# A change to a kernel

A Trainium2 kernel in raw Bass. Each change is traced through the code before it is run; then its result is given, and at the end why.

## The inputs

From the reference program:

~~~python
kernel_name = 'mk_conv_seq_d1_conv_nchw256_136b67'
_drawn_inputs = setup_inputs
def setup_inputs(seed: int = 0):
    np.random.seed(seed)
    _w = jnp.asarray
    def _rec_inputs():
        import jax
        import jax.numpy as jnp
        _gk = jax.random.key(seed)
        x = -0.0002928 + 1 * jax.random.normal(jax.random.fold_in(_gk, 1), (4, 256, 64, 64), jnp.float32)
        return x
    x = _rec_inputs()
    def _L0_conv_setup():
        import jax, jax.numpy as jnp
        import numpy as np
        B, C, H, W = (4, 256, 64, 64)
        CK = C // 8
        key = jax.random.key(seed)
        ks = jax.random.split(key, 9)
        s = 0.02
        return {'x': jax.random.normal(ks[0], (B, C, H, W), dtype=jnp.float32), 'Wq': jax.random.normal(ks[1], (CK, C), dtype=jnp.float32) * s, 'bq': jnp.zeros((CK,), dtype=jnp.float32), 'Wk': jax.random.normal(ks[2], (CK, C), dtype=jnp.float32) * s, 'bk': jnp.zeros((CK,), dtype=jnp.float32), 'Wv': jax.random.normal(ks[3], (C, C), dtype=jnp.float32) * s, 'bv': jnp.zeros((C,), dtype=jnp.float32), 'gamma': jnp.asarray(0.01, dtype=jnp.float32), 'Wf': jax.random.normal(ks[4], (C, 2 * C), dtype=jnp.float32) * s, 'bf': jnp.zeros((C,), dtype=jnp.float32)}
    _L0_conv_all = _L0_conv_setup()
    _L0_conv_in = {k: v for k, v in _L0_conv_all.items() if k in ('Wq', 'bq', 'Wk', 'bk', 'Wv', 'bv', 'gamma', 'Wf', 'bf', )}
    del _L0_conv_all
    return {
        "x": x,
        "L0_conv_Wq": _L0_conv_in["Wq"],
        "L0_conv_bq": _L0_conv_in["bq"],
        "L0_conv_Wk": _L0_conv_in["Wk"],
        "L0_conv_bk": _L0_conv_in["bk"],
        "L0_conv_Wv": _L0_conv_in["Wv"],
        "L0_conv_bv": _L0_conv_in["bv"],
        "L0_conv_gamma": _L0_conv_in["gamma"],
        "L0_conv_Wf": _L0_conv_in["Wf"],
        "L0_conv_bf": _L0_conv_in["bf"],
    }
def setup_inputs(seed=0):
    import zlib
    import numpy as np
    out = dict(_drawn_inputs(seed))
    spreads = {'L0_conv_bq': (0.0, 2.0),
     'L0_conv_bk': (0.0, 2.0),
     'L0_conv_bv': (0.0, 2.0),
     'L0_conv_bf': (0.0, 0.1)}
    factors = {'L0_conv_Wq': 25.934, 'L0_conv_Wk': 25.584, 'L0_conv_Wv': 25.517}
    for name, (base, spread) in spreads.items():
        noise = np.random.default_rng([zlib.crc32(name.encode()), seed]).standard_normal(out[name].shape)
        drawn = base * np.exp(spread * noise) if base else spread * noise
        out[name] = jnp.asarray(drawn.astype(out[name].dtype))
    for name, factor in factors.items():
        out[name] = (out[name] * factor).astype(out[name].dtype)
    return out
~~~

## The kernel

This version passes the check below.

~~~python
import concourse.bass as bass
from concourse import mybir
from contextlib import ExitStack
F32 = mybir.dt.float32
F32R = mybir.dt.float32r
ALU = mybir.AluOpType
ACT = mybir.ActivationFunctionType
AX_X = mybir.AxisListType.X
P = 128
W = 512
def attention_conv(nc, x, wkqT, wv, wf1T, wf2T, vectors, out):
    IMAGES, C_IN, N = x.shape
    CK = wkqT.shape[1] // 2
    VECTORS = vectors.shape[1]
    KT = C_IN // P
    CHUNKS = N // W
    JT = N // P
    PAIRS = JT // 2
    QT = W // P
    JC = W // P
    MAXMM = QT * CHUNKS
    R3 = 3 * CK
    RM = R3 + 2
    SCALE = float(CK) ** -0.5
    LAST = CHUNKS - 1
    PB = 4
    FIN_SLOT = 11
    IP = 4
    assert C_IN == KT * P == 2 * P and R3 == 96 and CHUNKS == 8 and PAIRS == 16
    x_v = x.rearrange("b (k p) n -> b p k n", p=P)
    out_v = out.rearrange("b (k p) n -> b p k n", p=P)
    with ExitStack() as ctx:
        def sb(name, shape, dt):
            return ctx.enter_context(nc.sbuf_tensor(name, shape, dt))
        def sem(name):
            return ctx.enter_context(nc.semaphore(name))
        keys = sb("keys", [RM, N], F32R)
        queries = sb("queries", [RM, N], F32R)
        q_stat = sb("q_stat", [R3, W], F32R)
        val_hi = sb("val_hi", [P, JT, C_IN], F32R)
        val_lo = sb("val_lo", [P, JT, C_IN], F32R)
        conv = sb("conv", [P, KT, N], F32)
        xf = sb("xf", [P, 2, KT, W], F32)
        probs = sb("probs", [P, PB, 2, W], F32)
        hi = sb("hi", [P, 2, 2, W], F32R)
        lo = sb("lo", [P, 2, 2, W], F32R)
        acc = sb("acc", [P, 2, W], F32)
        acc_sum = sb("acc_sum", [P, W], F32)
        acc_hi = sb("acc_hi", [P, W], F32R)
        acc_lo = sb("acc_lo", [P, W], F32R)
        o_raw = sb("o_raw", [P, KT, W], F32)
        part_max = sb("part_max", [P, QT, CHUNKS], F32)
        cols = sb("cols", [P, QT, RM], F32R)
        inv_sum = sb("inv_sum", [P, W], F32)
        neg_max = sb("neg_max", [P, QT, 1], F32)
        wvf_hi = sb("wvf_hi", [P, KT, C_IN], F32R)
        wvf_lo = sb("wvf_lo", [P, KT, C_IN], F32R)
        wf2_hi = sb("wf2_hi", [P, KT, C_IN], F32R)
        wf2_lo = sb("wf2_lo", [P, KT, C_IN], F32R)
        wkq_hi = sb("wkq_hi", [P, KT, 4, CK], F32R)
        wkq_lo = sb("wkq_lo", [P, KT, 4, CK], F32R)
        kq = sb("kq", [P, W], F32R)
        place_k = sb("place_k", [P, R3], F32R)
        place_q = sb("place_q", [P, R3], F32R)
        ident = sb("ident", [P, P], F32R)
        ones = sb("ones", [P, P], F32R)
        vec = sb("vec", [P, VECTORS], F32)
        bv_c, bf_c, gam = vec[:, 0:KT], vec[:, KT:2 * KT], vec[:, 2 * KT:2 * KT + 1]
        bkq = vec[:, 2 * KT + 1:2 * KT + 2]
        bias = sb("bias", [P, KT], F32)
        raw = conv[:, 0, :]
        wv_raw = raw[:, 0:512].rearrange("p (k n) -> p k n", k=KT)
        wf1_raw = raw[:, 512:1024].rearrange("p (k n) -> p k n", k=KT)
        wf2_raw = raw[:, 1024:1536].rearrange("p (k n) -> p k n", k=KT)
        wkq_raw = raw[:, 1536:1536 + KT * 2 * CK].rearrange("p (k n) -> p k n", k=KT)
        id_raw = raw[:, 1792:1920]
        ps_s = ctx.enter_context(nc.psum_tensor("ps_s", [P, 4, W], F32))
        ps_m = ctx.enter_context(nc.psum_tensor("ps_m", [P, 2, W], F32))
        ps_o = ctx.enter_context(nc.psum_tensor("ps_o", [P, KT, W], F32))
        wkq_loaded, wvf_loaded, wf2_loaded = sem("wkq_loaded"), sem("wvf_loaded"), sem("wf2_loaded")
        vec_loaded = sem("vec_loaded")
        id_zeroed = sem("id_zeroed")
        id_made = sem("id_made")
        wkq_hi_done, wf2_hi_done = sem("wkq_hi_done"), sem("wf2_hi_done")
        wkq_split, wf2_split = sem("wkq_split"), sem("wf2_split")
        w_split = sem("w_split")
        wvf_ready = sem("wvf_ready")
        wvf_hi_done = sem("wvf_hi_done")
        consts_done = sem("consts_done")
        x_loaded = [sem(f"x_loaded{i}") for i in range(2)]
        x_hi_done = sem("x_hi_done")
        x_split = sem("x_split")
        kq_ready, kq_hi_done, kq_split = sem("kq_ready"), sem("kq_hi_done"), sem("kq_split")
        k_placed, q_placed, k_out, q_out = sem("k_placed"), sem("q_placed"), sem("k_out"), sem("q_out")
        conv_ready, conv_done = sem("conv_ready"), sem("conv_done")
        v_ready, v_hi_done, v_free = sem("v_ready"), sem("v_hi_done"), sem("v_free")
        q_stat_ready = sem("q_stat_ready")
        m_ready, m_free = sem("m_ready"), sem("m_free")
        neg_max_done, cols_hi_done, cols_ready = sem("neg_max_done"), sem("cols_hi_done"), sem("cols_ready")
        rows_ready, max_rows_copied = sem("rows_ready"), sem("max_rows_copied")
        s_ready, probs_done, exp_done = sem("s_ready"), sem("probs_done"), sem("exp_done")
        p_hi_done, p_lo_done, pv_done = sem("p_hi_done"), sem("p_lo_done"), sem("pv_done")
        acc_done, acc_folded = sem("acc_done"), sem("acc_folded")
        acc_hi_done, acc_lo_done = sem("acc_hi_done"), sem("acc_lo_done")
        sums0_ready = sem("sums0_ready")
        sums_ready, inv_done, last_sums_copied = sem("sums_ready"), sem("inv_done"), sem("last_sums_copied")
        o_copied0, o_copied1, o_raw_free = sem("o_copied0"), sem("o_copied1"), sem("o_raw_free")
        o_scaled, finished = sem("o_scaled"), sem("finished")
        stored = [sem(f"stored{i}") for i in range(CHUNKS)]
        def span(n):
            return bass.ds(n * W, W)
        def snap(eng, value):
            return value if isinstance(value, int) else eng.snap(value)
        def images(eng, project, attend, finish_last):
            def project_image(b, first):
                project(b, 0, 0, None if first else 0, False)
                project(b, 0, 1, None if first else 1, False)
                with eng.Fori(1, CHUNKS // 2 - 1) as c2:
                    project(b, c2, 0, None, False)
                    project(b, c2, 1, None, False)
                project(b, CHUNKS // 2 - 1, 0, None, False)
                project(b, CHUNKS // 2 - 1, 1, None, True)
            def attend_image(b, last_image):
                attend(b, 0, True, False, last_image)
                with eng.Fori(1, LAST) as n:
                    attend(b, n, False, False, last_image)
                attend(b, LAST, False, True, last_image)
            project_image(0, True)
            with eng.Fori(0, IMAGES - 1) as b:
                attend_image(b, False)
                project_image(b + 1, False)
            attend_image(IMAGES - 1, True)
            finish_last(IMAGES * CHUNKS)
        block = ctx.enter_context(nc.Block())
        @block.sync
        def _(sp):
            def load(b, c):
                sp.dma_start(xf[:, c % 2], x_v[bass.ds(b, 1), :, :, c * W:(c + 1) * W].rearrange(
                    "b p k n -> p (b k) n")).then_inc(x_loaded[c % 2], 16)
            def store(b, n):
                sp.wait_ge(finished, b * CHUNKS + (n + 2))
                sp.dma_start(out_v[bass.ds(b, 1), :, :, n * W:(n + 1) * W].rearrange("b p k n -> p (b k) n"),
                             conv[:, :, n * W:(n + 1) * W]).then_inc(stored[n], 16)
            for c in range(CHUNKS):
                if c >= 2:
                    sp.wait_ge(x_split, c - 1)
                load(0, c)
                if c == 0:
                    sp.dma_start(vec[:], vectors).then_inc(vec_loaded, 16)
            with sp.Fori(0, IMAGES - 1) as b:
                stores = {0: (0, 1), 2: range(2, LAST), LAST: (LAST,)}
                for c in range(CHUNKS):
                    for n in stores.get(c, ()):
                        store(b, n)
                    sp.wait_ge(x_split, b * CHUNKS + (CHUNKS + c - 1))
                    sp.wait_ge(stored[c], b * 16 + 16)
                    load(b + 1, c)
            for n in range(CHUNKS):
                store(IMAGES - 1, n)
            for n in range(CHUNKS):
                sp.wait_ge(stored[n], 16 * IMAGES)
        @block.tensor
        def _(pe):
            def fold_weights():
                pe.wait_ge(wvf_loaded, 32)
                pe.wait_ge(vec_loaded, 16)
                for ct in range(KT):
                    for k in range(KT):
                        nc.tensor.matmul(ps_o[:, ct, 0:C_IN], wv_raw[:, k, ct * P:(ct + 1) * P], wf1_raw[:, k, :],
                                         start=(k == 0), stop=(k == KT - 1))
                for ot in range(KT):
                    for k in range(KT):
                        last = nc.tensor.matmul(ps_m[:, ot, 0:1], wf1_raw[:, k, ot * P:(ot + 1) * P], bv_c[:, k:k + 1],
                                                start=(k == 0), stop=(k == KT - 1))
                last.then_inc(wvf_ready, 1)
            def product3(dst, a_hi, a_lo, b_hi, b_lo, halfway=None):
                terms = [(a, b, k) for k in range(KT) for a, b in ((a_hi, b_hi), (a_hi, b_lo), (a_lo, b_hi))]
                for i, (a, b, k) in enumerate(terms):
                    if i == len(terms) // 2 and halfway:
                        halfway()
                    last = nc.tensor.matmul(dst, a(k), b(k), start=(i == 0), stop=(i == len(terms) - 1))
                return last
            def max_scores(B, k):
                i, c = k % QT, k // QT
                pe.wait_ge(m_free, B * MAXMM + k + 1)
                nc.tensor.matmul(ps_m[:, k % 2], q_stat[:, i * P:(i + 1) * P], keys[0:R3, c * W:(c + 1) * W],
                                 start=True, stop=True).then_inc(m_ready, 1)
            def project(b, c2, p, finishing, last_chunk):
                c = c2 * 2 + p
                C = snap(pe, b * CHUNKS + c)
                xh = lambda k: hi[:, p, k, :]
                xl = lambda k: lo[:, p, k, :]
                def project_kq():
                    product3(ps_s[:, 0], lambda k: wkq_hi[:, k], lambda k: wkq_lo[:, k], xh, xl).then_inc(kq_ready, 1)
                def place_kq():
                    pe.wait_ge(kq_split, C + 1)
                    nc.tensor.matmul(ps_s[0:R3, 0], place_k[:], kq[:], start=True, stop=True).then_inc(k_placed, 1)
                    nc.tensor.matmul(ps_s[0:R3, 1], place_q[:], kq[:], start=True, stop=True).then_inc(q_placed, 1)
                def convolve(ot, halfway=None):
                    product3(ps_s[:, 2 + ot], lambda k: wf2_hi[:, k, ot * P:(ot + 1) * P],
                             lambda k: wf2_lo[:, k, ot * P:(ot + 1) * P], xh, xl, halfway).then_inc(conv_ready, 1)
                def project_values(j):
                    if j % 2 == 0:
                        pe.wait_ge(v_free, C * 2 + (j // 2 + 1))
                    last = product3(ps_o[:, j // 2, (j % 2) * C_IN:(j % 2 + 1) * C_IN],
                                    lambda k: hi[:, p, k, j * P:(j + 1) * P], lambda k: lo[:, p, k, j * P:(j + 1) * P],
                                    lambda k: wvf_hi[:, k], lambda k: wvf_lo[:, k])
                    if j % 2:
                        last.then_inc(v_ready, 1)
                def max_scores_0(j):
                    if j == 0:
                        pe.wait_ge(k_out, C + 1)
                        pe.wait_ge(q_stat_ready, b * (CHUNKS + 1) + 1)
                    pe.wait_ge(m_free, b * (CHUNKS * MAXMM) + (c * QT + (j + 1)))
                    nc.tensor.matmul(ps_m[:, j % 2], q_stat[:, j * P:(j + 1) * P], keys[0:R3, span(c)],
                                     start=True, stop=True).then_inc(m_ready, 1)
                pe.wait_ge(x_split, C + 1)
                if last_chunk:
                    project_kq()
                    convolve(0)
                    convolve(1, place_kq)
                    max_scores_0(0)
                    max_scores_0(1)
                    project_values(0)
                    max_scores_0(2)
                    max_scores_0(3)
                    project_values(1)
                    project_values(2)
                    turn_columns(b * CHUNKS)
                    project_values(3)
                    pe.wait_ge(q_out, C + 1)
                    pe.wait_ge(max_rows_copied, b * CHUNKS + 1)
                    scores(0, 0)
                    pe.wait_ge(conv_done, C * 2 + 2)
                    scores(0, 1)
                    return
                very_first = isinstance(C, int) and C == 0
                if very_first:
                    pe.wait_ge(wkq_split, 1)
                project_kq()
                if very_first:
                    fold_weights()
                    pe.wait_ge(wf2_split, 1)
                convolve(0)
                if finishing == 0:
                    sum_probs(b * CHUNKS)
                convolve(1, place_kq)
                if very_first:
                    pe.wait_ge(w_split, 1)
                if finishing == 0:
                    pe.wait_ge(o_copied0, b * CHUNKS)
                    pe.wait_ge(o_copied1, b * CHUNKS)
                for j in range(JC):
                    project_values(j)
                    if j == JC - 1:
                        pe.wait_ge(q_out, C + 1)
                        pe.wait_ge(conv_done, C * 2 + 2)
                    if j == 1 and finishing == 0:
                        pe.wait_ge(last_sums_copied, b)
                    max_scores_0(j)
            def turn_columns(B):
                pe.wait_ge(cols_ready, B + 1)
                for i in range(QT):
                    last = nc.tensor.matmul(ps_m[0:RM, 0, i * P:(i + 1) * P], cols[:, i, :], ident[:],
                                            start=True, stop=True)
                last.then_inc(rows_ready, 1)
            def sum_probs(B):
                pe.wait_ge(acc_lo_done, B)
                nc.tensor.matmul(ps_m[:, 1], ones[:], acc_hi[:], start=True, stop=False)
                nc.tensor.matmul(ps_m[:, 1], ones[:], acc_lo[:], start=False, stop=True).then_inc(sums_ready, 1)
            def scores(n, t):
                for h in range(2):
                    j = 2 * t + h
                    last = nc.tensor.matmul(ps_s[:, 2 * (t % 2) + h], keys[:, j * P:(j + 1) * P], queries[:, span(n)],
                                            start=True, stop=True)
                last.then_inc(s_ready, 1)
            def attend(b, n, first, last_block, last_image):
                B = snap(pe, b * CHUNKS + n)
                for t in range(PAIRS):
                    if not first and t == FIN_SLOT:
                        if not last_block:
                            pe.wait_ge(m_free, B * MAXMM + (2 * MAXMM + 2))
                        sum_probs(B)
                    if t == FIN_SLOT + 1 and not last_block:
                        turn_columns(B + 1)
                    if not first and t == FIN_SLOT + 4:
                        pe.wait_ge(inv_done, B * IP)
                    lead = {c: [(v, hi, h, c) for h in range(2) for v in (val_hi, val_lo)] for c in range(KT)}
                    trail = {c: [(val_hi, lo, h, c) for h in range(2)] for c in range(KT)}
                    if t < PAIRS - 1:
                        terms = lead[0] + lead[1] + trail[0] + trail[1]
                    else:
                        terms = lead[0] + trail[0] + lead[1] + trail[1]
                    after_lead = max(i for i, term in enumerate(terms) if term[1] is hi) + 1
                    if t == 0 and not last_block:
                        pe.wait_ge(q_stat_ready, b * (CHUNKS + 1) + (n + 2))
                        max_scores(B + 1, 0)
                        max_scores(B + 1, 1)
                    pe.wait_ge(p_hi_done, B * PAIRS + (t + 1))
                    if t == 0 and first:
                        pe.wait_ge(v_free, b * (2 * CHUNKS) + (2 * CHUNKS + 2))
                    elif t == 0:
                        pe.wait_ge(o_copied0, B)
                    for i, (v, p, h, c) in enumerate(terms):
                        if p is lo and terms[i - 1][1] is hi:
                            pe.wait_ge(p_lo_done, B * PAIRS + (t + 1))
                        if i == after_lead:
                            if t < PAIRS - 2:
                                scores(n, t + 2)
                            elif not last_block:
                                if t == PAIRS - 2:
                                    pe.wait_ge(max_rows_copied, B + 2)
                                scores(n + 1, t + 2 - PAIRS)
                        if t == 0 and i == len(lead[0]) and not first:
                            pe.wait_ge(o_copied1, B)
                        last = nc.tensor.matmul(ps_o[:, c], v[:, 2 * t + h, c * P:(c + 1) * P], p[:, t % 2, h, :],
                                                start=(t == 0 and i in (0, len(lead[0]))),
                                                stop=(t == PAIRS - 1 and i in (5, 11)))
                        if t == PAIRS - 1 and i == 5:
                            last.then_inc(sums0_ready, 1)
                        if i == len(terms) - 1:
                            last.then_inc(pv_done, 1)
                        k = 3 * t + i // 4
                        if not last_block and i % 4 == 1 and k < MAXMM and k > 1:
                            max_scores(B + 1, k)
            def finish_last(B):
                sum_probs(B)
            images(pe, project, attend, finish_last)
        @block.scalar
        def _(act):
            act.dma_start(wkq_raw, wkqT.rearrange("(k p) n -> p k n", p=P)).then_inc(wkq_loaded, 16)
            act.dma_start(wv_raw, wv.rearrange("(k p) n -> p k n", p=P)).then_inc(wvf_loaded, 16)
            act.dma_start(wf1_raw, wf1T.rearrange("(k p) n -> p k n", p=P)).then_inc(wvf_loaded, 16)
            act.dma_start(wf2_raw, wf2T.rearrange("(k p) n -> p k n", p=P)).then_inc(wf2_loaded, 16)
            act.wait_ge(wkq_loaded, 16)
            nc.scalar.activation(wkq_hi[:].rearrange("p k (r u) c -> p k r (u c)", r=2),
                                 wkq_raw.unsqueeze(2).broadcast_to((P, KT, 2, 2 * CK)), ACT.Copy).then_inc(wkq_hi_done, 1)
            def split_x(C, p, k, reused):
                act.wait_ge(x_loaded[p], k * 16)
                if reused:
                    act.wait_ge(v_ready, C * 2 - 2)
                nc.scalar.activation(hi[:, p], xf[:, p], ACT.Copy).then_inc(x_hi_done, 1)
            def project(b, c2, p, finishing, last_chunk):
                c = c2 * 2 + p
                C = snap(act, b * CHUNKS + c)
                if isinstance(C, int) and C == 0:
                    split_x(0, 0, 1, False)
                    act.wait_ge(wf2_loaded, 16)
                    nc.scalar.activation(wf2_hi[:], wf2_raw, ACT.Copy).then_inc(wf2_hi_done, 1)
                if finishing == 0:
                    split_acc(b * CHUNKS)
                act.wait_ge(kq_ready, C + 1)
                if isinstance(C, int) and C == 0:
                    act.wait_ge(vec_loaded, 16)
                nc.scalar.activation(kq[:], ps_s[:, 0], ACT.Identity, bias=bkq).then_inc(kq_hi_done, 1)
                if isinstance(C, int) and C == 0:
                    act.wait_ge(wvf_ready, 1)
                    nc.scalar.activation(wvf_hi[:], ps_o[:, :, 0:C_IN], ACT.Copy).then_inc(wvf_hi_done, 1)
                    act.wait_ge(w_split, 1)
                def keys_out():
                    act.wait_ge(k_placed, C + 1)
                    nc.scalar.activation(keys[0:R3, span(c)], ps_s[0:R3, 0], ACT.Copy).then_inc(k_out, 1)
                def conv_out(ot):
                    act.wait_ge(conv_ready, C * 2 + (ot + 1))
                    nc.scalar.activation(conv[:, ot, span(c)], ps_s[:, 2 + ot], ACT.Identity,
                                         bias=bias[:, ot:ot + 1]).then_inc(conv_done, 1)
                if finishing == 0:
                    act.wait_ge(sums_ready, b * CHUNKS)
                    nc.scalar.activation(inv_sum[:], ps_m[:, 1], ACT.Copy).then_inc(last_sums_copied, 1)
                if last_chunk:
                    conv_out(0)
                    keys_out()
                    conv_out(1)
                else:
                    if finishing == 0:
                        act.wait_ge(pv_done, b * (CHUNKS * PAIRS))
                    split_x(C + 1, 1 - p, b * (CHUNKS // 2) + (c2 + p) + 1, not (isinstance(c, int) and c == 0))
                    conv_out(0)
                    keys_out()
                    conv_out(1)
                for h in range(2):
                    act.wait_ge(v_ready, C * 2 + (h + 1))
                    nc.scalar.activation(val_hi[:, bass.ds(c * JC + 2 * h, 2), :],
                                         ps_o[:, h].rearrange("p (j c) -> p j c", j=2), ACT.Copy).then_inc(v_hi_done, 1)
                if last_chunk:
                    exp(b * CHUNKS, 0, None)
                    exp(b * CHUNKS, 1, None)
            def exp(B, t, pool_count):
                banks = ps_s[:, 2 * (t % 2):2 * (t % 2) + 2]
                act.wait_ge(s_ready, B * PAIRS + (t + 1))
                nc.scalar.activation(hi[:, t % 2], banks, ACT.Exp, scale=SCALE).then_inc(p_hi_done, 1)
                if pool_count is not None:
                    act.wait_ge(acc_done, pool_count)
                nc.scalar.activation(probs[:, t % PB], banks, ACT.Exp, scale=SCALE).then_inc(probs_done, 1)
                nc.scalar.activation(banks, banks, ACT.Exp, scale=SCALE).then_inc(exp_done, 1)
            def added(B, t):
                return B * (PAIRS - 1) + max(t, 1)
            def copy_sums(B):
                act.wait_ge(sums0_ready, B)
                act.wait_ge(finished, B)
                nc.scalar.activation(o_raw[:, 0], ps_o[:, 0], ACT.Copy).then_inc(o_copied0, 1)
            def split_acc(B):
                act.wait_ge(acc_folded, B)
                nc.scalar.activation(acc_hi[:], acc_sum[:], ACT.Copy).then_inc(acc_hi_done, 1)
            def attend(b, n, first, last_block, last_image):
                B = snap(act, b * CHUNKS + n)
                for t in range(PAIRS):
                    if t == 2 and not first:
                        split_acc(B)
                    if t == PAIRS - 1:
                        if last_block and not last_image:
                            act.wait_ge(pv_done, B * PAIRS + (PAIRS - 1))
                            split_x(B + 1, 0, b * (CHUNKS // 2) + (CHUNKS // 2 + 1), False)
                        copy_sums(B + 1)
                    ahead = t + 2
                    if ahead < PB:
                        exp(B, ahead, None if first else B * (PAIRS - 1) + (ahead + 1 - PB))
                    elif ahead < PAIRS:
                        exp(B, ahead, added(B, ahead - PB))
                    elif not last_block:
                        exp(B + 1, ahead - PAIRS, added(B, ahead - PB))
            images(act, project, attend, split_acc)
        @block.vector
        def _(dve):
            dve.wait_ge(wkq_hi_done, 1)
            nc.vector.tensor_tensor(wkq_lo[:].rearrange("p k (r u) c -> p k r (u c)", r=2),
                                    wkq_raw.unsqueeze(2).broadcast_to((P, KT, 2, 2 * CK)),
                                    wkq_hi[:].bitcast(F32).rearrange("p k (r u) c -> p k r (u c)", r=2),
                                    ALU.subtract).then_inc(wkq_split, 1)
            def setup_constants():
                dve.wait_ge(id_made, 1)
                nc.vector.tensor_copy(ident[:], id_raw)
                for g, (from_k, from_q) in enumerate([(0, 1), (0, 3), (2, 1)]):
                    s = slice(g * CK, (g + 1) * CK)
                    nc.vector.tensor_copy(place_k[:, s], id_raw[:, from_k * CK:(from_k + 1) * CK])
                    nc.vector.tensor_copy(place_q[:, s], id_raw[:, from_q * CK:(from_q + 1) * CK])
                nc.vector.memset(ones[:].bitcast(F32), 1.0)
                nc.vector.memset(cols[:].bitcast(F32), 0.0)
                nc.vector.memset(keys[R3:RM, :].bitcast(F32), 1.0)
            def setup_wf2():
                dve.wait_ge(wf2_hi_done, 1)
                nc.vector.tensor_tensor(wf2_lo[:], wf2_raw, wf2_hi[:].bitcast(F32), ALU.subtract).then_inc(wf2_split, 1)
            def setup_values():
                dve.wait_ge(wvf_hi_done, 1)
                nc.vector.tensor_tensor(wvf_lo[:], ps_o[:, :, 0:C_IN], wvf_hi[:].bitcast(F32), ALU.subtract)
                nc.vector.scalar_tensor_tensor(bias[:], ps_m[:, :, 0], gam, bf_c, ALU.mult, ALU.add).then_inc(w_split, 1)
            dve.sem_inc(v_free, 2)
            dve.sem_inc(m_free, 2)
            def split_x(C, p):
                dve.wait_ge(x_hi_done, C + 1)
                nc.vector.tensor_tensor(lo[:, p], xf[:, p], hi[:, p].bitcast(F32), ALU.subtract).then_inc(x_split, 1)
            def chunk_max(B, i, c):
                dve.wait_ge(m_ready, B * MAXMM + (c * QT + (i + 1)))
                nc.vector.reduce_max(part_max[:, i, bass.ds(c, 1)], ps_m[:, i % 2], AX_X).then_inc(m_free, 1)
            def project(b, c2, p, finishing, last_chunk):
                c = c2 * 2 + p
                C = snap(dve, b * CHUNKS + c)
                def kq_lo():
                    dve.wait_ge(kq_hi_done, C + 1)
                    tail = kq[2 * CK:4 * CK]
                    nc.vector.scalar_tensor_tensor(tail, ps_s[2 * CK:4 * CK, 0], bkq[2 * CK:4 * CK], tail.bitcast(F32),
                                                   ALU.add, ALU.subtract).then_inc(kq_split, 1)
                def queries_out():
                    dve.wait_ge(q_placed, C + 1)
                    nc.vector.tensor_copy(queries[0:R3, span(c)], ps_s[0:R3, 1]).then_inc(q_out, 1)
                def values_lo(h):
                    dve.wait_ge(v_hi_done, C * 2 + (h + 1))
                    split_v(c, h)
                if last_chunk:
                    kq_lo()
                    queries_out()
                    chunk_max(b * CHUNKS, 0, c)
                    chunk_max(b * CHUNKS, 1, c)
                    chunk_max(b * CHUNKS, 2, c)
                    chunk_max(b * CHUNKS, 3, c)
                    max_columns(b * CHUNKS)
                    copy_max_rows(b * CHUNKS, 0)
                    set_q_stat(1)
                    values_lo(0)
                    values_lo(1)
                    split_p(b * CHUNKS, 0)
                    return
                if isinstance(C, int) and C == 0:
                    split_x(0, 0)
                    setup_wf2()
                    setup_constants()
                if finishing == 0:
                    copy_sums(b * CHUNKS)
                    split_acc(b * CHUNKS)
                kq_lo()
                if isinstance(C, int) and C == 0:
                    setup_values()
                queries_out()
                if isinstance(c, int) and c == 0:
                    dve.wait_ge(q_out, C + 1)
                    set_q_stat(0)
                split_x(C + 1, 1 - p)
                chunk_max(b * CHUNKS, 0, c)
                chunk_max(b * CHUNKS, 1, c)
                if finishing is not None:
                    invert_copied_sums(b, 2 * finishing)
                values_lo(0)
                chunk_max(b * CHUNKS, 2, c)
                if finishing is not None:
                    invert_copied_sums(b, 2 * finishing + 1)
                chunk_max(b * CHUNKS, 3, c)
                values_lo(1)
                if finishing == 1:
                    scale_sums(b * CHUNKS)
            def split_v(c, h):
                j2 = bass.ds(c * JC + 2 * h, 2)
                nc.vector.tensor_tensor(val_lo[:, j2, :], ps_o[:, h].rearrange("p (j c) -> p j c", j=2),
                                        val_hi[:, j2, :].bitcast(F32), ALU.subtract).then_inc(v_free, 1)
            def split_p(B, t):
                dve.wait_ge(exp_done, B * PAIRS + (t + 1))
                nc.vector.tensor_tensor(lo[:, t % 2], ps_s[:, 2 * (t % 2):2 * (t % 2) + 2],
                                        hi[:, t % 2].bitcast(F32), ALU.subtract).then_inc(p_lo_done, 1)
            def split_acc(B):
                dve.wait_ge(acc_hi_done, B)
                nc.vector.tensor_tensor(acc_lo[:], acc_sum[:], acc_hi[:].bitcast(F32), ALU.subtract).then_inc(acc_lo_done, 1)
            def set_q_stat(n):
                nc.vector.tensor_copy(q_stat[:], queries[0:R3, span(n)].bitcast(F32)).then_inc(q_stat_ready, 1)
            def max_columns(B):
                dve.wait_ge(m_free, B * MAXMM + (MAXMM + 2))
                nc.vector.tensor_reduce(neg_max[:], part_max[:], AX_X, ALU.max, negate=True).then_inc(neg_max_done, 1)
                dve.wait_ge(neg_max_done, B + 1)
                nc.vector.tensor_copy(cols[:, :, R3:R3 + 1], neg_max[:]).then_inc(cols_hi_done, 1)
                dve.wait_ge(cols_hi_done, B + 1)
                nc.vector.tensor_tensor(cols[:, :, R3 + 1:R3 + 2], neg_max[:], cols[:, :, R3:R3 + 1].bitcast(F32),
                                        ALU.subtract).then_inc(cols_ready, 1)
            def invert_copied_sums(b, i):
                dve.wait_ge(last_sums_copied, b)
                s = slice(i * (W // IP), (i + 1) * (W // IP))
                nc.vector.reciprocal(inv_sum[:, s], inv_sum[:, s]).then_inc(inv_done, 1)
            def invert_sums(B, parts):
                dve.wait_ge(sums_ready, B)
                for i in parts:
                    s = slice(i * (W // IP), (i + 1) * (W // IP))
                    nc.vector.reciprocal(inv_sum[:, s], ps_m[:, 1, s]).then_inc(inv_done, 1)
            def copy_max_rows(B, n):
                dve.wait_ge(rows_ready, B + 1)
                nc.vector.tensor_copy(queries[R3:RM, span(n)], ps_m[R3:RM, 0]).then_inc(max_rows_copied, 1)
            def scale_sums(B):
                dve.wait_ge(o_copied0, B)
                dve.wait_ge(o_copied1, B)
                dve.wait_ge(inv_done, B * IP)
                nc.vector.scalar_tensor_tensor(o_raw[:], o_raw[:], gam[:, 0:1],
                                               inv_sum[:].unsqueeze(1).broadcast_to((P, KT, W)),
                                               ALU.mult, ALU.mult).then_inc(o_scaled, 1)
            def copy_sums(B):
                dve.wait_ge(pv_done, B * PAIRS)
                dve.wait_ge(finished, B)
                nc.vector.tensor_copy(o_raw[:, 1], ps_o[:, 1]).then_inc(o_copied1, 1)
            def attend(b, n, first, last_block, last_image):
                B = snap(dve, b * CHUNKS + n)
                for t in range(PAIRS):
                    if t == 0 and not first:
                        copy_sums(B)
                    if t == FIN_SLOT and not last_block:
                        max_columns(B + 1)
                    if t == FIN_SLOT and not first:
                        invert_sums(B, range(0, 2))
                    if t == FIN_SLOT + 1 and not last_block:
                        copy_max_rows(B + 1, n + 1)
                    if t == FIN_SLOT + 1 and not first:
                        invert_sums(B, range(2, 3))
                    if t == FIN_SLOT + 2 and not first:
                        invert_sums(B, range(3, 4))
                        scale_sums(B)
                    if t == PAIRS - 1 and not last_block:
                        set_q_stat((n + 2) % CHUNKS)
                    ks = [k for k in (3 * t, 3 * t + 1, 3 * t + 2) if k < MAXMM and not last_block]
                    for k in ks[:2]:
                        chunk_max(B + 1, k % QT, k // QT)
                    if t < PAIRS - 1 or not last_block:
                        if t > 0 or not first:
                            dve.wait_ge(pv_done, B * PAIRS + t)
                        split_p(B, t + 1)
                    for k in ks[2:]:
                        chunk_max(B + 1, k % QT, k // QT)
                    if t == 2 and not first:
                        split_acc(B)
                    if t == PAIRS - 1 and last_block and not last_image:
                        split_x(B + 1, 0)
            def finish_last(B):
                copy_sums(B)
                split_acc(B)
                invert_sums(B, range(IP))
                scale_sums(B)
            images(dve, project, attend, finish_last)
        @block.gpsimd
        def _(pool):
            nc.gpsimd.memset(id_raw, 0.0).then_inc(id_zeroed, 1)
            pool.wait_ge(id_zeroed, 1)
            nc.gpsimd.affine_select(out=id_raw, in_=id_raw, compare_op=ALU.not_equal, fill=1.0, base=0,
                                    pattern=[[-1, P]], channel_multiplier=1).then_inc(id_made, 1)
            pool.sem_inc(finished, 1)
            def add(B, t):
                pool.wait_ge(probs_done, B * PAIRS + (t + 1))
                if t == 1:
                    nc.gpsimd.tensor_tensor(acc[:], probs[:, 0], probs[:, 1], ALU.add).then_inc(acc_done, 1)
                else:
                    pool.wait_ge(acc_done, B * (PAIRS - 1) + (t - 1))
                    nc.gpsimd.tensor_tensor(acc[:], acc[:], probs[:, t % PB], ALU.add).then_inc(acc_done, 1)
            def finish(B, n):
                pool.wait_ge(o_scaled, B)
                nc.gpsimd.tensor_tensor(conv[:, :, span(n)], conv[:, :, span(n)], o_raw[:], ALU.add).then_inc(finished, 1)
            def project(b, c2, p, finishing, last_chunk):
                if finishing == 0:
                    finish(b * CHUNKS, LAST)
            def attend(b, n, first, last_block, last_image):
                B = snap(pool, b * CHUNKS + n)
                if first:
                    add(B, 1)
                for t in range(PAIRS):
                    if t == FIN_SLOT + 2 and not first:
                        finish(B, n - 1)
                    if t == PAIRS - 2:
                        pool.wait_ge(acc_done, B * (PAIRS - 1) + (PAIRS - 1))
                        nc.gpsimd.tensor_tensor(acc_sum[:], acc[:, 0], acc[:, 1], ALU.add).then_inc(acc_folded, 1)
                    if t < PAIRS - 2:
                        add(B, t + 2)
                    elif not last_block and t == PAIRS - 1:
                        pool.wait_ge(acc_folded, B + 1)
                        add(B + 1, 1)
            images(pool, project, attend, lambda B: finish(B, LAST))
def kernel(**inputs):
    import numpy as np
    import concourse.bacc as bacc
    from concourse.bass_utils import run_bass_kernel_spmd
    x = np.asarray(inputs["x"])
    images, c, h, w = x.shape
    arg = {name.removeprefix("L0_conv_"): np.asarray(a) for name, a in inputs.items()}
    vectors = np.zeros((P, 2 * (c // P) + 2), np.float32)
    vectors[:, 0:c // P] = arg["bv"].reshape(-1, P).T
    vectors[:, c // P:2 * (c // P)] = arg["bf"].reshape(-1, P).T
    vectors[:, -2] = arg["gamma"]
    vectors[:, -1] = np.concatenate([arg["bk"], arg["bq"], arg["bk"], arg["bq"]])
    arrays = {
        "x": x.reshape(images, c, h * w),
        "wkqT": np.concatenate([arg["Wk"], arg["Wq"]]).T,
        "wv": arg["Wv"],
        "wf1T": arg["Wf"][:, :c].T, "wf2T": arg["Wf"][:, c:].T,
        "vectors": vectors,
    }
    arrays = {name: np.ascontiguousarray(a) for name, a in arrays.items()}
    nc = bacc.Bacc("TRN2", target_bir_lowering=False, num_devices=1)
    args = [nc.dram_tensor(name, a.shape, mybir.dt.from_np(a.dtype), kind="ExternalInput").ap()
            for name, a in arrays.items()]
    out = nc.dram_tensor("out", (images, c, h * w), F32, kind="ExternalOutput").ap()
    attention_conv(nc, *args, out)
    result = run_bass_kernel_spmd(nc, [arrays], core_ids=[0])
    return result.results[0]["out"].reshape(images, c, h, w)
~~~

## The check

Each version is built for the chip and then run in the instruction-level simulator with its race detector on. The run must end, and the outputs must be finite and agree with the reference within bounds. A version can fail by a data race, a semaphore race, a deadlock, NaN or inf, wrong values, a read of memory that it has not written, or a refusal by the build. The simulator fills memory that was never written with NaN and refuses most reads of bytes that still belong to an earlier tile.

## Change 1, to the kernel above

~~~diff
--- before.py
+++ after.py
@@ -305,6 +305,8 @@
                         if p is lo and terms[i - 1][1] is hi:
                             pe.wait_ge(p_lo_done, B * PAIRS + (t + 1))
                         if i == after_lead:
+                            if t == 0 and first:
+                                pe.wait_ge(probs_done, B * PAIRS + 1)
                             if t < PAIRS - 2:
                                 scores(n, t + 2)
                             elif not last_block:
@@ -332,6 +334,8 @@
             act.dma_start(wv_raw, wv.rearrange("(k p) n -> p k n", p=P)).then_inc(wvf_loaded, 16)
             act.dma_start(wf1_raw, wf1T.rearrange("(k p) n -> p k n", p=P)).then_inc(wvf_loaded, 16)
             act.dma_start(wf2_raw, wf2T.rearrange("(k p) n -> p k n", p=P)).then_inc(wf2_loaded, 16)
+            act.wait_ge(id_made, 1)
+            nc.scalar.activation(inv_sum[:, 0:1], id_raw[:, 0:1], ACT.Exp)
             act.wait_ge(wkq_loaded, 16)
             nc.scalar.activation(wkq_hi[:].rearrange("p k (r u) c -> p k r (u c)", r=2),
                                  wkq_raw.unsqueeze(2).broadcast_to((P, KT, 2, 2 * CK)), ACT.Copy).then_inc(wkq_hi_done, 1)
@@ -383,7 +387,12 @@
                     nc.scalar.activation(val_hi[:, bass.ds(c * JC + 2 * h, 2), :],
                                          ps_o[:, h].rearrange("p (j c) -> p j c", j=2), ACT.Copy).then_inc(v_hi_done, 1)
                 if last_chunk:
-                    exp(b * CHUNKS, 0, None)
+                    B = b * CHUNKS
+                    act.wait_ge(s_ready, B * PAIRS + 1)
+                    nc.scalar.activation(hi[:, 0], ps_s[:, 0:2], ACT.Exp, scale=SCALE).then_inc(p_hi_done, 1)
+                    nc.scalar.activation(ps_s[:, 0:2], ps_s[:, 0:2], ACT.Exp, scale=SCALE).then_inc(exp_done, 1)
+                    act.wait_ge(exp_done, B * PAIRS + 1)
+                    nc.scalar.activation(probs[:, 0], ps_s[:, 0:2], ACT.Copy).then_inc(probs_done, 1)
                     exp(b * CHUNKS, 1, None)
             def exp(B, t, pool_count):
                 banks = ps_s[:, 2 * (t % 2):2 * (t % 2) + 2]
@@ -398,7 +407,7 @@
             def copy_sums(B):
                 act.wait_ge(sums0_ready, B)
                 act.wait_ge(finished, B)
-                nc.scalar.activation(o_raw[:, 0], ps_o[:, 0], ACT.Copy).then_inc(o_copied0, 1)
+                nc.scalar.activation(o_raw[:, 0], ps_o[:, 0], ACT.Identity, scale=gam).then_inc(o_copied0, 1)
             def split_acc(B):
                 act.wait_ge(acc_folded, B)
                 nc.scalar.activation(acc_hi[:], acc_sum[:], ACT.Copy).then_inc(acc_hi_done, 1)
@@ -474,9 +483,9 @@
                     chunk_max(b * CHUNKS, 2, c)
                     chunk_max(b * CHUNKS, 3, c)
                     max_columns(b * CHUNKS)
+                    values_lo(0)
                     copy_max_rows(b * CHUNKS, 0)
                     set_q_stat(1)
-                    values_lo(0)
                     values_lo(1)
                     split_p(b * CHUNKS, 0)
                     return
@@ -505,8 +514,6 @@
                     invert_copied_sums(b, 2 * finishing + 1)
                 chunk_max(b * CHUNKS, 3, c)
                 values_lo(1)
-                if finishing == 1:
-                    scale_sums(b * CHUNKS)
             def split_v(c, h):
                 j2 = bass.ds(c * JC + 2 * h, 2)
                 nc.vector.tensor_tensor(val_lo[:, j2, :], ps_o[:, h].rearrange("p (j c) -> p j c", j=2),
@@ -544,13 +551,12 @@
                 dve.wait_ge(o_copied0, B)
                 dve.wait_ge(o_copied1, B)
                 dve.wait_ge(inv_done, B * IP)
-                nc.vector.scalar_tensor_tensor(o_raw[:], o_raw[:], gam[:, 0:1],
-                                               inv_sum[:].unsqueeze(1).broadcast_to((P, KT, W)),
-                                               ALU.mult, ALU.mult).then_inc(o_scaled, 1)
+                nc.vector.tensor_tensor(o_raw[:], o_raw[:], inv_sum[:].unsqueeze(1).broadcast_to((P, KT, W)),
+                                        ALU.mult).then_inc(o_scaled, 1)
             def copy_sums(B):
                 dve.wait_ge(pv_done, B * PAIRS)
                 dve.wait_ge(finished, B)
-                nc.vector.tensor_copy(o_raw[:, 1], ps_o[:, 1]).then_inc(o_copied1, 1)
+                nc.vector.tensor_scalar(o_raw[:, 1], ps_o[:, 1], gam, None, ALU.mult).then_inc(o_copied1, 1)
             def attend(b, n, first, last_block, last_image):
                 B = snap(dve, b * CHUNKS + n)
                 for t in range(PAIRS):
@@ -587,6 +593,10 @@
                 split_acc(B)
                 invert_sums(B, range(IP))
                 scale_sums(B)
+                dve.wait_ge(o_scaled, B)
+                dve.wait_ge(finished, B)
+                nc.vector.tensor_tensor(conv[:, :, span(LAST)], conv[:, :, span(LAST)], o_raw[:],
+                                        ALU.add).then_inc(finished, 1)
             images(dve, project, attend, finish_last)
         @block.gpsimd
         def _(pool):
@@ -607,7 +617,13 @@
                 nc.gpsimd.tensor_tensor(conv[:, :, span(n)], conv[:, :, span(n)], o_raw[:], ALU.add).then_inc(finished, 1)
             def project(b, c2, p, finishing, last_chunk):
                 if finishing == 0:
-                    finish(b * CHUNKS, LAST)
+                    B = b * CHUNKS
+                    pool.wait_ge(o_copied0, B)
+                    pool.wait_ge(o_copied1, B)
+                    pool.wait_ge(inv_done, B * IP)
+                    nc.gpsimd.tensor_tensor(o_raw[:], o_raw[:], inv_sum[:].unsqueeze(1).broadcast_to((P, KT, W)),
+                                            ALU.mult).then_inc(o_scaled, 1)
+                    finish(B, LAST)
             def attend(b, n, first, last_block, last_image):
                 B = snap(pool, b * CHUNKS + n)
                 if first:
@@ -623,7 +639,7 @@
                     elif not last_block and t == PAIRS - 1:
                         pool.wait_ge(acc_folded, B + 1)
                         add(B + 1, 1)
-            images(pool, project, attend, lambda B: finish(B, LAST))
+            images(pool, project, attend, lambda B: None)
 def kernel(**inputs):
     import numpy as np
     import concourse.bacc as bacc
~~~

### Trace

1. The hunks.
- PE `attend`: a new wait on `probs_done` before `scores(n, 2)` at t=0 of the first block.
- ACT start: a wait on `id_made`, then an Exp from `id_raw[:, 0:1]` into `inv_sum[:, 0:1]`, with no increment.
- ACT last chunk: `exp(B, 0)` is reordered to hi, in-place Exp on `ps_s` banks 0-1, wait `exp_done`, Copy of the banks into `probs[:, 0]`.
- ACT `copy_sums`: Identity with `scale=gam`.
- DVE last chunk: `values_lo(0)` moves ahead of `copy_max_rows`.
- DVE `project`: `scale_sums` at `finishing == 1` is removed, with its waits on `o_copied0`, `o_copied1`, `inv_done`.
- DVE `scale_sums` loses `gam`; DVE `copy_sums` multiplies by `gam`.
- DVE `finish_last` adds `o_raw` into `conv` itself and increments `finished`.
- Pool `project` scales `o_raw`, increments `o_scaled`, then calls `finish`; Pool's final `finish` is removed.

2. Early Exp, read side. `id_raw` is `conv[:, 0, 1792:1920]`, written by Pool's memset and `affine_select(...).then_inc(id_made, 1)`; `act.wait_ge(id_made, 1)` covers it. The next writer of those bytes is ACT's own `conv_out(0)` for chunk 3 (columns 1536-2047), many waits later on the same queue. The values are 0 or 1, so the result is finite.

3. Early Exp, write side. The next writer of `inv_sum[:, 0]` is DVE's `invert_sums(1, range(0, 2))`, in image 0, block 1, after `sums_ready >= 1`. Is the uncounted ACT write ordered before it? `sums_ready` follows `acc_lo_done`, which follows `acc_hi_done`, incremented by a later ACT activation. The Trainium skill's page "PSUM — Partial Sum Buffer" states that the ScalarE queue is strict FIFO and that an engine-attached increment fires on completion. Thousands of ACT instructions and waits lie between the two, and the first one after it, the `wkq_hi` Copy, touches other bytes. The chain through `acc_hi_done` orders the two writes.

4. Reordered exp, values. Image 0, B=0: `s_ready >= 1`, Exp into `hi[:, 0]` (`p_hi_done` 1), in-place Exp (`exp_done` 1), `act.wait_ge(exp_done, B * PAIRS + 1)`, Copy into `probs[:, 0]` (`probs_done` 1). The own-engine read after write is closed by that wait. Each counter still gains one for t=0, so totals stay 16 per block; for b=3, B=24, all thresholds are 385. The values in `probs[:, 0]` are the same exponentials. `pool_count` was None here, so no `acc_done` wait is lost.

5. PE overwrite of banks 0-1. Before, `p_lo_done` implied that every ACT read of the banks had ended, because the in-place Exp came last. Now the Copy comes after `exp_done`. `scores(n, 2)` writes banks 0-1; the new `pe.wait_ge(probs_done, B * PAIRS + 1)` stands just before it at `i == after_lead` (8). For B=0 the threshold 1 is reached only by the Copy. The PE write is ordered.

6. DVE's reader of banks 0-1. The last chunk on DVE ends with `split_p(b * CHUNKS, 0)`:
`dve.wait_ge(exp_done, B * PAIRS + (t + 1))`, then a `tensor_tensor` into `lo[:, 0]` that reads `ps_s[:, 0:2]`.
In the passing code `exp_done` came from ACT's last access to those banks, so DVE read them alone. Now the same value, `exp_done` = 1 for B=0, releases both DVE's read and ACT's Copy of `ps_s[:, 0:2]`, on all 128 partitions. Does any other wait separate them?
- DVE's earlier waits in the last chunk are `kq_hi_done`, `q_placed`, `m_ready`, `m_free`, `neg_max_done`, `cols_hi_done`, `rows_ready`, `v_hi_done`. The latest ACT event among them is `v_hi_done >= 16` (C=7, h=1), which ACT raises before the exps. DVE has no wait on `probs_done` anywhere.
- ACT's Copy waits only on `exp_done`; it has no wait on `p_lo_done`.
Nothing orders the two reads. The same page of the Trainium skill states that two engines on one bank and quadrant at once collide, a ScalarE read against a VectorE read included, with an error and wrong data for the readers. DVE will have finished `values_lo(1)` during the two 1024-element exps and will be parked at the wait, so the two reads start together. This is a PSUM bank conflict on banks 0 and 1 at the end of image 0's projection, and again at 129, 257 and 385.

7. Moved `values_lo(0)`. It waits `v_hi_done >= 15`, which needs `v_ready >= 15` from `project_values(1)`. PE issues that before `turn_columns`, and it needs `v_free >= 15` (2 at the start plus 14) and earlier `m_free` counts. `project_values(2)` waits `v_free >= 16`, met at chunk 6, and writes bank `ps_o[:, 1]` while DVE reads `ps_o[:, 0]`. No cycle forms and the banks differ.

8. Scaling by `gam`. Both halves of `o_raw` now carry gamma once, and the scale step multiplies by `inv_sum` only. `gam` is a [128, 1] fp32 SBUF slice, a legal per-partition scalar for both engines, and each instruction has one PSUM input. `vec_loaded` was waited on by ACT at C=0 and reaches DVE through `wvf_hi_done`. The product is unchanged up to rounding.

9. Pool's scaling, b=1, B=8. Operands `o_raw` and `inv_sum` are in SBUF, legal for GpSimd. It waits `o_copied0 >= 8`, `o_copied1 >= 8`, `inv_done >= 32`. Blocks 1-7 give 28; `invert_copied_sums` adds 2 in chunk 0 and 2 in chunk 1, so 32 arrives in chunk 1. Is there a cycle? DVE's chunk 1 depends on `split_x(9, 1)`, so on `load(1, 1)`, which needs `stored[0]` and `stored[1]`, so `finished >= 3`, long met. `store(0, 7)` needs `finished >= 9` and stands at c=7, after the loads of chunks 0-6. The run proceeds. `finish` waits `o_scaled >= 8`, raised by Pool's own multiply, which orders the Q7 cores. The next writer of `inv_sum` is `invert_sums(9)`, after DVE's `copy_sums(9)` waits `finished >= 9`, raised after the multiply. The `o_raw` writers wait on the same count. `conv` span 7 is rewritten only after `stored[7]` through the load chain.

10. Final add on DVE, B=32. `o_scaled >= 32` closes the own-engine read of `o_raw`; `finished >= 32` (1 plus 31 finishes) orders it after Pool's last increment. It raises 33, and `store(3, 7)` waits 24 + 9 = 33. The counts agree.

11. Weighing. Steps 2-5 and 7-10 close on named waits and counts. Step 6 does not: ACT's new Copy and DVE's `split_p(0, 0)` read `ps_s` banks 0-1 with no semaphore between them on any schedule, first at the end of image 0's projection. The uncertainty is whether the detector reports a read against a read; the check lists PSUM bank conflicts under data races. The forecast is a failure by a PSUM bank conflict there.

Verdict before the run: it fails with a data race (chance of passing: 22 in 100).

### Result

The version failed with a data race.

~~~text
PsumBankConflict: PSUM bank conflict (core 0): Activation READ(ps_s) and the earlier DVE READ(ps_s) both use PSUM bank 0, partitions 0-31, and nothing orders them: the earlier instruction is DVE instruction #93 and engine Activation is only synchronized with DVE instructions through #90.
Prior Instruction I-5037 : DVE TensorTensor wait:S[exp_done]>=1 out=[dt.float32r@lo_set:[[2048, 128], [1, 1024]]] in=[dt.float32@ps_s_set:[[2048, 128], [1, 1024]], dt.float32@hi_set:[[2048, 128], [1, 1024]]] op=AluOpType.subtract  update:S[p_lo_done]++1
Current Instruction I-3698 : ACT Activation wait:S[exp_done]>=1 out=[dt.float32@probs_set:[[4096, 128], [1, 1024]]] in=[dt.float32@ps_s_set:[[2048, 128], [1, 1024]], 0, 1, 0] func=ActivationFunctionType.Copy  update:S[probs_done]++1
~~~

## Trying a fix

Step 6 found this: DVE #93, I-5037, is `split_p(0, 0)`, and I-3698 is the Copy; both wait on `exp_done` 1. Activation knows DVE only through #90. The Copy needs DVE's read finished, which `p_lo_done` at `B * PAIRS + 1` signals.

~~~diff
--- before.py
+++ after.py
@@ -393,4 +393,5 @@
                     nc.scalar.activation(ps_s[:, 0:2], ps_s[:, 0:2], ACT.Exp, scale=SCALE).then_inc(exp_done, 1)
                     act.wait_ge(exp_done, B * PAIRS + 1)
+                    act.wait_ge(p_lo_done, B * PAIRS + 1)
                     nc.scalar.activation(probs[:, 0], ps_s[:, 0:2], ACT.Copy).then_inc(probs_done, 1)
                     exp(b * CHUNKS, 1, None)
~~~

DVE's subtract now ends before the Copy reads banks 0 and 1. It needs only `exp_done` and earlier events, so no cycle forms. `p_lo_done` gains 16 per block, giving thresholds 1, 129, 257 and 385. PE still waits on `probs_done` before overwriting the banks. The remaining risk is a hidden fault in the later hunks, chiefly Pool's scaling or the final DVE addition; their counts and read orders agree. Chance of passing: 90 in 100.

The patched version passed the check.

The run confirms that ordering the Copy after `split_p` closes the fault in the simulator; the patched version was not run on a chip. The patch cures it. It gives up overlap: ACT's Copy, and `exp(b * CHUNKS, 1, None)` queued behind it, now wait for DVE's subtract. The code shows another place: a DVE wait on `probs_done` before that `split_p`. The other hunks passed only together, so none is proven alone.

## Why change 1 failed

The rule stands in the message and in the Trainium skill's page "PSUM — Partial Sum Buffer": two engines may not use one bank and quadrant at once, reads included. In the passing kernel the in-place Exp was ACT's last access to the banks, so its increment protected `split_p`. By that page a chip raises `PSUM_COLLISION` and the colliding readers mostly get wrong data, so a chip would be harmed when the reads overlap (not run).

The trace in hindsight. Step 6 decided it, and the patched version bears it out: one added wait between the two reads was enough to pass. Three details need correction. Step 3's "thousands" is too many: about 120 activations, with their waits, lie between the early Exp and the first `acc_hi_done`, and the order rests on that chain, not on the number. In step 7, 2 plus 14 is 16, the value of `v_free` after chunk 6; the threshold 15 is 2 plus 13, and both waits are met. Step 11 says the check lists PSUM bank conflicts, but the printed check does not name them; the result is what classes this one as a data race. The doubt in step 11, whether a read against a read is reported, is settled: it is. Step 9 is incomplete: in chunk 1 the last two inversions stand after `split_x(10, 0)`, which needs `load(1, 2)` and so `finished >= 8`, not only `finished >= 3`. Pool's `finish` in block 7 of image 0 raises that count before the new multiply, so there is still no cycle. The patch removes none of the lines judged in steps 2 to 5 and 7 to 10, and the patched version passed in the simulator. The failing run stopped at image 0, so the repeats at 129, 257 and 385 follow from the 128 counts per image and were not seen. Step 6's claim that the reads "start together" is a timing estimate; the message shows only the missing order.

To carry over. When instructions that touch a PSUM bank are reordered on one engine, check that the semaphore which releases another engine to that bank is still raised by the last access to it or by a later compute instruction of the same engine, or that a later access waits for the other engine. A read counts as an access, since two engines reading one bank and quadrant at once collide.
